# A change to a kernel

A Trainium2 kernel in Tile for eight cores. Each change is traced through the code before it is run; then its result is given, and at the end why.

## The inputs

From the reference program:

~~~python
kernel_name = 'mk_decoder_preln_d1_seqx_r4_11f102'
~~~

The reference program's inputs, by name, type and shape, before any split over the cores:

~~~text
x: bfloat16 [32, 256, 256]
ctx_1024: bfloat16 [32, 256, 256]
L0_attn_ln1_w: bfloat16 [256]
L0_attn_ln1_b: bfloat16 [256]
L0_attn_ln2_w: bfloat16 [256]
L0_attn_ln2_b: bfloat16 [256]
L0_attn_att_tmk: bfloat16 [1, 1, 256]
L0_attn_att_tmv: bfloat16 [1, 1, 256]
L0_attn_att_tmr: bfloat16 [1, 1, 256]
L0_attn_time_decay: bfloat16 [256]
L0_attn_time_first: bfloat16 [256]
L0_attn_Wk: bfloat16 [256, 256]
L0_attn_Wv: bfloat16 [256, 256]
L0_attn_Wr: bfloat16 [256, 256]
L0_attn_Wo: bfloat16 [256, 256]
L0_attn_ffn_tmk: bfloat16 [1, 1, 256]
L0_attn_ffn_tmr: bfloat16 [1, 1, 256]
L0_attn_Wkey: bfloat16 [1024, 256]
L0_attn_Wrec: bfloat16 [256, 256]
L0_attn_Wval: bfloat16 [256, 1024]
L0_ffn_U1: bfloat16 [256, 64]
L0_ffn_V1: bfloat16 [64, 1024]
L0_ffn_b1: bfloat16 [1024]
L0_ffn_U2: bfloat16 [1024, 64]
L0_ffn_V2: bfloat16 [64, 256]
L0_ffn_b2: bfloat16 [256]
~~~

## The kernel

This version passes the check below.

~~~python
import numpy as np
import concourse.bass as bass
from concourse import mybir
from concourse.masks import make_identity
F = mybir.ActivationFunctionType
A = mybir.AluOpType
X = mybir.AxisListType.X
BF = mybir.dt.bfloat16
FP = mybir.dt.float32
EPS = 1e-5
P = 128
NS = 4
T = 256
BIAS = {0: 20000, 1: 18000, 2: 12000, 3: 6000, 4: 0}
C = 256
CORES = ("core_a", "core_b", "hbm")
def input_shard_spec():
    return {"x": (CORES, None, None), "ctx_1024": (CORES, None, None)}
def _tables():
    p = np.arange(P)
    r = p // 16
    mask = np.zeros((1, 512), np.float32)
    mp = np.zeros((P, 7, 256), np.float32)
    for L in range(1, 8):
        mask[0, (8 + L) * 8:(8 + L) * 8 + L] = -1e18
        mask[0, 128 + L * 8:128 + L * 8 + 8 - L] = -1e18
        for c in range(P):
            mp[c, L - 1, 128 + c if c // 16 >= L else (8 - L) * 16 + c] = 1.0
    mask[0, 256:448] = mask[0, 0:192]
    e8 = np.zeros((P, 8), np.float32)
    e8[p, r] = 1.0
    return mask, mp.reshape(P, -1), e8
class Ap:
    def __init__(self, tile, steps, stand):
        self.tile, self.steps, self.stand = tile, steps, stand
    def _step(self, f, stand):
        return Ap(self.tile, self.steps + [f], stand)
    def __getitem__(self, k):
        try:
            st = self.stand[k]
        except IndexError:
            st = self.stand
        return self._step(lambda a: a[k], st)
    def rearrange(self, p, **kw):
        return self._step(lambda a: a.rearrange(p, **kw), self.stand.reshape(self.stand.shape[0], -1))
    def unsqueeze(self, d):
        return self._step(lambda a: a.unsqueeze(d), self.stand)
    def to_broadcast(self, sh):
        return self._step(lambda a: a.to_broadcast(sh), np.broadcast_to(np.int8(0), sh))
    @property
    def n(self):
        return max(1, self.stand.size // self.stand.shape[0]) if self.stand.ndim else 1
    def real(self):
        a = self.tile.real()
        for f in self.steps:
            a = f(a)
        return a
class Tl:
    def __init__(self, pool, shape, dt, kw, psum):
        self.pool, self.shape, self.dt, self.kw, self.psum = pool, shape, dt, kw, psum
        self.tag = (id(pool), kw.get("tag", kw["name"]))
        self.bufs = kw.get("bufs", pool.bufs)
        self._r = None
        self.left = 0
        self.free_at = 0.0
    def __getitem__(self, k):
        return Ap(self, [lambda a: a[k]], np.broadcast_to(np.int8(0), self.shape)[k])
    def real(self):
        if self._r is None:
            self._r = self.pool.pool.tile(self.shape, self.dt, **self.kw)
        return self._r
class Pl:
    def __init__(self, pool, bufs, psum=False):
        self.pool, self.bufs, self.psum = pool, bufs, psum
    def tile(self, shape, dt, **kw):
        return Tl(self, shape, dt, kw, self.psum)
class Op:
    pass
class Planner:
    HOP = 190
    def __init__(self):
        self.ops, self.last_w, self.readers, self.group = [], {}, {}, 0
    def add(self, eng, fn, outs, ins, dur, lat=0, table=None, dma=False):
        o = Op()
        o.eng, o.fn, o.dur, o.lat, o.table, o.group = eng, fn, dur, lat, table, self.group
        o.tiles, o.deps, o.succ = [], set(), []
        o.dma = dma
        for t in ins:
            o.deps.update(self.last_w.get(t, ()))
        for t in outs:
            rd, ws = self.readers.get(t, ()), self.last_w.get(t, [])
            o.deps.update(rd)
            if not (dma and t not in ins):
                o.deps.update(ws)
            else:
                o.deps.update(w for w in ws if not w.dma)
        o.deps.discard(o)
        for t in outs:
            self.last_w[t] = self.last_w.get(t, []) + [o] if dma else [o]
            self.readers[t] = []
        for t in ins:
            self.readers.setdefault(t, []).append(o)
        for t in set(outs) | set(ins):
            if isinstance(t, Tl):
                o.tiles.append(t)
                t.left += 1
        o.i = len(self.ops)
        self.ops.append(o)
        return o
    def plan(self, bias):
        ops = self.ops
        for o in ops:
            for d in o.deps:
                d.succ.append(o)
        for o in reversed(ops):
            o.cp = o.dur + o.lat + max((q.cp + (0 if q.eng == o.eng else self.HOP) for q in o.succ), default=0)
        prio = lambda o: o.cp + bias.get(o.group, 0)
        queues = {}
        for o in ops:
            for t in o.tiles:
                q = queues.setdefault(t.tag, [])
                if t not in q:
                    q.append(t)
        where = {t: (q, k) for q in queues.values() for k, t in enumerate(q)}
        for o in ops:
            o.need = len(o.deps)
            o.ready = 0.0
        cand = {}
        free, table, order = {}, [None], []
        for o in ops:
            if o.need == 0:
                cand.setdefault(o.eng, []).append(o)
        def slot_time(o):
            t0 = 0.0
            for t in o.tiles:
                q, k = where[t]
                if k >= t.bufs:
                    p = q[k - t.bufs]
                    for z in q[:k - t.bufs + 1]:
                        if z.left:
                            return None
                    t0 = max(t0, p.free_at)
            return t0
        n = 0
        while n < len(ops):
            best = None
            for e, cs in cand.items():
                f = free.get(e, 0.0)
                rs = []
                for o in cs:
                    st = slot_time(o)
                    if st is not None:
                        rs.append((max(o.ready, st), o))
                if not rs:
                    continue
                t = max(f, min(r for r, _ in rs))
                if best is None or t < best[0]:
                    best = (t, e, rs)
            assert best is not None, "no instruction can go"
            t, e, rs = best
            pick, pk = None, None
            for r, o in rs:
                if r <= t + 30:
                    sw = o.table is not None and o.table != table[0]
                    key = (prio(o) - (2500 if sw else 0), -o.i)
                    if pk is None or key > pk:
                        pick, pk, pr = o, key, max(r, t)
            o = pick
            d = o.dur
            if o.table is not None and o.table != table[0]:
                d += 1283
                table[0] = o.table
            o.start, end = pr, pr + d
            free[e] = end
            cand[e].remove(o)
            for tl in o.tiles:
                tl.left -= 1
                tl.free_at = max(tl.free_at, end + o.lat + self.HOP)
            for q in o.succ:
                q.need -= 1
                q.ready = max(q.ready, end + o.lat + (0 if q.eng == e else self.HOP))
                if q.need == 0:
                    cand.setdefault(q.eng, []).append(q)
            order.append(o)
            n += 1
        self.span = max(free.values())
        return order
def _real(a):
    return a.real() if isinstance(a, Ap) else a
class Rec:
    def __init__(self, plan, name, eng, dma=None):
        self.plan, self.name, self.eng = plan, name, eng
    def __getattr__(self, op):
        def call(*a, **kw):
            f = getattr(self.eng, op)
            aps = [v for v in list(a) + list(kw.values()) if isinstance(v, Ap)]
            out = kw["out"] if "out" in kw else a[0]
            ins = [v for v in aps if v is not out]
            acc = op == "matmul" and not kw.get("start")
            outs = [out.tile] if isinstance(out, Ap) else []
            dur, lat, table = self.cost(op, out, ins, a, kw)
            self.plan.add(self.name, lambda: f(*[_real(v) for v in a], **{k: _real(v) for k, v in kw.items()}),
                          outs, [v.tile for v in ins if not (op == "dma_start" and v.tile in outs)] + (outs if acc else []), dur, lat, table,
                          op == "dma_start")
        return call
    def cost(self, op, out, ins, a, kw):
        n = out.n if isinstance(out, Ap) else 256
        psum = any(v.tile.psum for v in ins)
        wide = any(v.tile.dt == FP and v.n > 8 for v in ins + ([out] if isinstance(out, Ap) else []))
        ptr = sum(v.n == 1 for v in ins)
        big = max([v.n for v in ins], default=n)
        if op == "dma_start":
            size = n * 256
            return (560, 1700 + size // 300, None) if self.name == "G" else (400, 1600 + size // 300, None)
        if self.name == "PE":
            return (25 if n <= 8 else 20 + 0.6 * n), 0, None
        if self.name == "S":
            f = [v for v in a if isinstance(v, F)][0]
            tab = {F.Exp: 0, F.Gelu_apprx_tanh: 11}.get(f)
            return (51 if psum else 93) + 0.833 * n + 93 * ptr, 0, tab
        if self.name == "G":
            if op == "memset":
                return 60, 0, None
            if any(v is A.pow for v in a):
                return 320 + 165 * n, 0, None
            return (70 + 2.25 * n if n > 8 else 165), 0, None
        if op == "tensor_tensor_scan":
            return 60 + 2.05 * n, 0, None
        if op == "reciprocal":
            return 50 + 6.3 * n, 0, None
        if op in ("bn_aggr", "memset"):
            return 75, 0, None
        if op in ("bn_stats", "tensor_reduce", "scalar_tensor_tensor"):
            return 66 + 1.04 * max(big, n), 0, None
        if op in ("tensor_scalar", "tensor_copy"):
            per = (0.52 if not wide else 1.04) if psum else (0.26 if not wide else 0.52)
            return 66 + per * n + 55 * ptr, 0, None
        return 66 + (1.04 if wide or psum else 0.525) * n, 0, None
def kernel(tc, ins, outs):
    nc = tc.nc
    plan = Planner()
    SD = Rec(plan, "S", nc.scalar)
    V, G, S, PE, D = (Rec(plan, n, e) for n, e in (("V", nc.vector), ("G", nc.gpsimd), ("S", nc.scalar), ("PE", nc.tensor), ("D", nc.sync)))
    lp = nc.allow_low_precision(reason="bf16 activations, fp32 accumulation")
    lp.__enter__()
    I = {k.replace("L0_attn_", "a_").replace("L0_ffn_", "f_"): v for k, v in ins.items()}
    x, ctx = I["x"], I["ctx_1024"]
    out = outs[0]
    from contextlib import ExitStack
    es = ExitStack()
    with es:
        cp = Pl(es.enter_context(tc.sbuf_pool(name="const", bufs=1)), 1)
        wk = Pl(es.enter_context(tc.sbuf_pool(name="work", bufs=2)), 2)
        pmm = Pl(es.enter_context(tc.psum_pool(name="pmm", bufs=1)), 1, True)
        turn = [0]
        def prep_tag(n=4):
            turn[0] = (turn[0] + 1) % n
            return ("res2", "res3", "wk2", "wk3")[turn[0]]
        drp = es.enter_context(tc.tile_pool(name="dr", bufs=2, space=bass.MemoryType.DRAM))
        dr = Pl(drp, 2)
        ident = cp.pool.tile([P, P], BF, name="ident")
        make_identity(nc, ident[:])
        wn = {}
        def load_w(nm):
            R, K = I[nm].shape
            if R * K > 65536:
                t = wk.tile([P, R // P, K], BF, name="n_" + nm, tag="pwb")
            else:
                t = cp.tile([P, R // P, K], BF, name="n_" + nm)
            D.dma_start(out=t[:], in_=I[nm].rearrange("(o p) k -> p o k", p=P))
            wn[nm] = t
        xts = []
        def load_x(s):
            xt = cp.tile([P, 2, C], BF, name=f"xt{s}")
            D.dma_start(out=xt[:], in_=x[s].rearrange("(i p) c -> p i c", p=P))
            xts.append(xt)
        rows = cp.tile([32, P], BF, name="rows")
        vec = {}
        nrow = 0
        load_x(0)
        for nm in ("a_Wk", "a_Wv", "a_Wr"):
            load_w(nm)
        for k, nm in enumerate(("a_ln1_w", "a_ln1_b", "a_ln2_w", "a_ln2_b", "a_att_tmk", "a_att_tmv", "a_att_tmr",
                                "a_ffn_tmk", "a_ffn_tmr", "a_time_decay", "a_time_first", "f_b1")):
            ap = I[nm]
            if len(ap.shape) == 3:
                ap = ap[0, 0]
            n = ap.shape[0] // P
            (SD if k % 2 else G).dma_start(out=rows[nrow:nrow + n, :], in_=ap.rearrange("(h p) -> h p", p=P))
            vec[nm] = (nrow, n)
            nrow += n
        for s in range(1, NS):
            load_x(s)
        load_w("a_Wo")
        cts = cp.tile([P, NS * 2, C], BF, name="cts")
        for s in range(NS):
            SD.dma_start(out=cts[:, 2 * s:2 * s + 2, :], in_=ctx[s].rearrange("(i p) c -> p i c", p=P))
        for nm in ("a_Wkey", "a_Wrec", "a_Wval"):
            load_w(nm)
        mask_d, mp_d, e8_d = (nc.inline_tensor(t, name=f"tbl{k}") for k, t in enumerate(_tables()))
        maskt = cp.tile([1, 512], BF, name="maskt")
        G.dma_start(maskt[:], mask_d[:])
        e8 = cp.tile([P, 8], BF, name="e8")
        G.dma_start(e8[:], e8_d[:])
        mpt = cp.tile([P, 7, 256], BF, name="mpt")
        G.dma_start(mpt[:], mp_d[:].rearrange("p (a b) -> p a b", a=7))
        u1 = cp.tile([P, 2, 64], BF, name="u1")
        D.dma_start(out=u1[:], in_=I["f_U1"].rearrange("(o p) k -> p o k", p=P))
        v1 = cp.tile([64, 1024], BF, name="v1")
        D.dma_start(out=v1[:], in_=I["f_V1"][:, :])
        u2 = cp.tile([P, 8, 64], BF, name="u2")
        D.dma_start(out=u2[:], in_=I["f_U2"].rearrange("(o p) k -> p o k", p=P))
        v2 = cp.tile([65, C], BF, name="v2")
        D.dma_start(out=v2[0:64, :], in_=I["f_V2"][:, :])
        D.dma_start(out=v2[64:65, :], in_=I["f_b2"].rearrange("(o p) -> o p", o=1))
        ones = cp.tile([1, P], BF, name="ones")
        V.memset(ones[:], 1.0)
        neghalf = cp.tile([P, 4], FP, name="neghalf")
        V.memset(neghalf[:], -0.5)
        pv = pmm.tile([P, 32], BF, name="pv", tag=prep_tag())
        PE.transpose(pv[:, :nrow], rows[:nrow, :], ident[:nrow, :nrow])
        vecs = cp.tile([P, 32], FP, name="vecs")
        V.tensor_copy(vecs[:, :nrow], pv[:, :nrow])
        def vc(nm, h):
            a, n = vec[nm]
            return vecs[:, a + h:a + h + 1]
        om = cp.tile([P, 5, 2], FP, name="om")
        a0 = vec["a_att_tmk"][0]
        V.tensor_scalar(om[:].rearrange("p a b -> p (a b)"), vecs[:, a0:a0 + 10], -1.0, 1.0, A.mult, A.add)
        wdec = cp.tile([P, 2], FP, name="wdec")
        a0 = vec["a_time_decay"][0]
        S.activation(wdec[:], vecs[:, a0:a0 + 2], F.Exp)
        V.tensor_scalar(wdec[:], wdec[:], -1.0, None, A.mult)
        uh = cp.tile([P, 2], FP, name="uh")
        a0 = vec["a_time_first"][0]
        V.tensor_scalar(uh[:], vecs[:, a0:a0 + 2], 0.5, None, A.mult)
        def wtrans(nm, c, k):
            t = wn[nm]
            R = t.shape[1]
            for o0 in range(0, R, 4):
                n = min(4, R - o0)
                ps = pmm.tile([P, 512], BF, name="wtp", tag=prep_tag(k))
                for o in range(n):
                    PE.transpose(ps[:, o * P:(o + 1) * P], t[:, o0 + o, c * P:(c + 1) * P], ident[:])
                yield o0 * P, ps, n * P
        W = {}
        def wpair(nm, mixi, mixname, k):
            R = wn[nm].shape[1] * P
            wa = cp.tile([P, 2, R], BF, name="wa_" + nm)
            wb = cp.tile([P, 2, R], BF, name="wb_" + nm)
            W[nm] = (wa, wb)
            for c in range(2):
                for c0, ps, n in wtrans(nm, c, k):
                    V.tensor_scalar(wa[:, c, c0:c0 + n], ps[:, :n], vc(mixname, c), None, A.mult)
                    S.activation(wb[:, c, c0:c0 + n], ps[:, :n], F.Copy, scale=om[:, mixi, c:c + 1])
        def wsingle(nm, K, scale, k):
            wa = cp.tile([P, K // P, wn[nm].shape[1] * P], BF, name="wt_" + nm)
            W[nm] = wa
            for c in range(K // P):
                for c0, ps, n in wtrans(nm, c, k):
                    if c % 2:
                        S.activation(wa[:, c, c0:c0 + n], ps[:, :n], F.Copy, scale=scale)
                    else:
                        V.tensor_scalar(wa[:, c, c0:c0 + n], ps[:, :n], scale, None, A.mult)
        cts2 = [cp.tile([P, 16, 2 * T], BF, name=f"ct{k}") for k in range(2)]
        def cprep(k):
            ct = cts2[k]
            for s in range(2):
                for h in range(2):
                    ps = pmm.tile([P, 512], BF, name="ctp", tag=prep_tag())
                    for i in range(2):
                        PE.transpose(ps[:, i * P:(i + 1) * P], cts[:, 4 * k + 2 * s + i, h * P:(h + 1) * P], ident[:])
                    S.activation(ct[:, 8 - h, s * T:(s + 1) * T], ps[:, :T], F.Copy)
            for j in range(1, 8):
                D.dma_start(out=ct[0:P - 16 * j, j - 1, :], in_=ct[16 * j:P, 8, :])
                D.dma_start(out=ct[P - 16 * j:P, j - 1, :], in_=ct[0:16 * j, 7, :])
            for L in range(1, 8):
                D.dma_start(out=ct[0:16 * L, 8 + L, :], in_=ct[0:16 * L, 8, :])
                D.dma_start(out=ct[16 * L:P, 8 + L, :], in_=ct[0:P - 16 * L, 8, :])
        wpair("a_Wk", 0, "a_att_tmk", 4)
        wpair("a_Wv", 1, "a_att_tmv", 4)
        wpair("a_Wr", 2, "a_att_tmr", 4)
        cprep(0)
        cprep(1)
        wsingle("a_Wo", 256, 0.5, 2)
        wpair("a_Wrec", 4, "a_ffn_tmr", 2)
        wpair("a_Wkey", 3, "a_ffn_tmk", 2)
        wsingle("a_Wval", 1024, 0.5, 2)
        def stats(src, nm):
            st = wk.tile([P, 2, 6], FP, name="st_" + nm)
            mv = wk.tile([P, 2, 2], FP, name="mv_" + nm)
            for i in range(2):
                V.bn_stats(st[:, i, :], src[:, i, :])
            for i in range(2):
                V.bn_aggr(mv[:, i, :], st[:, i, :])
            return mv
        def normed(src, mv, nm):
            rs = wk.tile([P, 2, 2], FP, name="rs_" + nm)
            mr = wk.tile([P, 2], FP, name="mr_" + nm)
            G.tensor_scalar(rs[:, 0, :], mv[:, :, 1], EPS, None, A.add)
            G.tensor_scalar(mr[:], mv[:, :, 0], -1.0, None, A.mult)
            G.tensor_tensor(rs[:, 0, :], rs[:, 0, :], neghalf[:, :2], A.pow)
            G.tensor_tensor(rs[:, 1, :], mr[:], rs[:, 0, :], A.mult)
            n = wk.tile([P, 2, C], BF, name="n_" + nm)
            for i in range(2):
                S.activation(n[:, i, :], src[:, i, :], F.Identity, bias=rs[:, 1, i:i + 1], scale=rs[:, 0, i:i + 1])
            return n
        def feat_major(n, nm, s):
            ps = pmm.tile([P, 2, T], BF, name="tp_" + nm, tag=f"wk{s}")
            for h in range(2):
                for i in range(2):
                    PE.transpose(ps[:, h, i * P:(i + 1) * P], n[:, i, h * P:(h + 1) * P], ident[:])
            return ps
        def chain(s):
            plan.group = s + 1
            xt = xts[s]
            mv = stats(xt, "1")
            rs = wk.tile([P, 2, 2], FP, name="rs1")
            V.tensor_scalar(rs[:, 0, :], mv[:, :, 1], EPS, None, A.add)
            V.tensor_scalar(rs[:, 1, :], mv[:, :, 1], 1.0 + EPS, EPS * EPS, A.mult, A.add)
            G.tensor_tensor(rs[:].rearrange("p a b -> p (a b)"), rs[:].rearrange("p a b -> p (a b)"), neghalf[:, :4], A.pow)
            nmr = wk.tile([P, 2], FP, name="nmr")
            V.scalar_tensor_tensor(nmr[:], mv[:, :, 0], -1.0, rs[:, 0, :], A.mult, A.mult)
            n0 = wk.tile([P, 2, C], BF, name="n0")
            n1 = wk.tile([P, 2, C], BF, name="n1")
            for i in range(2):
                V.tensor_scalar(n1[:, i, :], xt[:, i, :], mv[:, i, 0:1], rs[:, 1, i:i + 1], A.subtract, A.mult)
            ps = feat_major(n1, "1", s)
            h1 = wk.tile([P, 2, T + 2], BF, name="h1")
            for h in range(2):
                G.memset(h1[:, h, 0:2], 0.0)
                S.activation(h1[:, h, 2:], ps[:, h, :], F.Identity, bias=vc("a_ln1_b", h), scale=vc("a_ln1_w", h))
            def mixmm(ps, wab, hb, m0, N=P):
                for c in range(2):
                    PE.matmul(ps, lhsT=wab[0][:, c, m0:m0 + N], rhs=hb[:, c, 2:], start=c == 0, stop=False)
                    PE.matmul(ps, lhsT=wab[1][:, c, m0:m0 + N], rhs=hb[:, c, 1:T + 1], start=False, stop=c == 1)
            pk = pmm.tile([P, 2, T], FP, name="pk", tag=f"wk{s}")
            for m in range(2):
                mixmm(pk[:, m, :], W["a_Wk"], h1, m * P)
            ks = wk.tile([P, 2, T], FP, name="ks")
            S.activation(ks[:], pk[:], F.Copy)
            pvv = pmm.tile([P, 2, T], FP, name="pvv", tag=f"res{s}" if s < 2 else f"wk{s}")
            for m in range(2):
                mixmm(pvv[:, m, :], W["a_Wv"], h1, m * P)
            vs = wk.tile([P, 2, T], BF, name="vs")
            S.activation(vs[:], pvv[:], F.Copy)
            pr = pmm.tile([P, 2, T], FP, name="pr", tag=f"wk{s}")
            for m in range(2):
                mixmm(pr[:, m, :], W["a_Wr"], h1, m * P)
            thr = wk.tile([P, 2, T], BF, name="thr")
            S.activation(thr[:], pr[:], F.Tanh, scale=0.5)
            pp = wk.tile([P, 2, T + 1], FP, name="pp")
            G.memset(pp[:, :, 0:1], -1e38)
            for h in range(2):
                V.tensor_tensor_scan(pp[:, h, 1:], wdec[:, h:h + 1].to_broadcast([P, T]), ks[:, h, :], -1e38, A.add, A.max)
            z1 = wk.tile([P, 2, T], BF, name="z1")
            z2 = wk.tile([P, 2, T], BF, name="z2")
            z3 = wk.tile([P, 2, T], BF, name="z3")
            V.tensor_tensor(z1[:], pp[:, :, 0:T], pp[:, :, 1:], A.subtract)
            G.tensor_tensor(z2[:], ks[:], pp[:, :, 1:], A.subtract)
            G.tensor_tensor(z3[:], ks[:], pp[:, :, 0:T], A.subtract)
            e1, th, e2 = z1, z3, z2
            for h in range(2):
                S.activation(e1[:, h, :], z1[:, h, :], F.Exp, bias=wdec[:, h:h + 1])
                S.activation(th[:, h, :], z3[:, h, :], F.Tanh, bias=uh[:, h:h + 1], scale=0.5)
            S.activation(e2[:], z2[:], F.Exp)
            e2v = wk.tile([P, 2, T], BF, name="e2v")
            V.tensor_tensor(e2v[:], e2[:], vs[:], A.mult)
            ab = wk.tile([P, 2, 2, T + 2], BF, name="ab")
            G.memset(ab[:, :, :, 0:1], 0.0)
            for h in range(2):
                V.tensor_tensor_scan(ab[:, 0, h, 1:T + 1], e1[:, h, :], e2v[:, h, :], 0.0, A.mult, A.add)
                V.tensor_tensor_scan(ab[:, 1, h, 1:T + 1], e1[:, h, :], e2[:, h, :], 0.0, A.mult, A.add)
            s1 = wk.tile([P, 2, T], BF, name="s1")
            sv = wk.tile([P, 2, 2, T], BF, name="sv")
            V.tensor_scalar(s1[:], th[:], -0.5, 0.5, A.mult, A.add)
            V.tensor_scalar(sv[:, 1], th[:], 0.5, 0.5, A.mult, A.add)
            V.tensor_tensor(sv[:, 0], sv[:, 1], vs[:], A.mult)
            nd = wk.tile([P, 2, 2, T], BF, name="nd")
            for k in range(2):
                V.tensor_tensor(nd[:, k], ab[:, k, :, 0:T], s1[:], A.mult)
            V.tensor_tensor(nd[:], nd[:], sv[:], A.add)
            rd = wk.tile([P, 2, T], BF, name="rd")
            V.reciprocal(rd[:], nd[:, 1])
            V.tensor_scalar(thr[:], thr[:], 1.0, None, A.add)
            yy = wk.tile([P, 2, T], BF, name="yy")
            V.tensor_tensor(yy[:], nd[:, 0], thr[:], A.mult)
            V.tensor_tensor(yy[:], yy[:], rd[:], A.mult)
            for i in range(2):
                S.activation(n0[:, i, :], xt[:, i, :], F.Identity, bias=nmr[:, i:i + 1], scale=rs[:, 0, i:i + 1])
            res = pmm.tile([P, 2, C], FP, name="res", tag=f"res{s}")
            for i in range(2):
                for c in range(2):
                    PE.matmul(res[:, i, :], lhsT=yy[:, c, i * P:(i + 1) * P], rhs=W["a_Wo"][:, c, :], start=i + c == 0, stop=False, skip_group_check=True)
            PE.matmul(res[:], lhsT=ident[:], rhs=n0[:], start=False, stop=True, skip_group_check=True)
            mv = stats(res, "2")
            n2 = normed(res, mv, "2")
            ps = feat_major(n2, "2", s)
            h2 = wk.tile([P, 2, T + 2], BF, name="h2")
            for h in range(2):
                G.memset(h2[:, h, 0:2], 0.0)
                S.activation(h2[:, h, 2:], ps[:, h, :], F.Identity, bias=vc("a_ln2_b", h), scale=vc("a_ln2_w", h))
            prec = pmm.tile([P, 2, C], FP, name="prec", tag=f"wk{s}")
            for i in range(2):
                for c in range(2):
                    PE.matmul(prec[:, i, :], lhsT=h2[:, c, 2 + i * P:2 + (i + 1) * P], rhs=W["a_Wrec"][0][:, c, :], start=c == 0, stop=False)
                    PE.matmul(prec[:, i, :], lhsT=h2[:, c, 1 + i * P:1 + (i + 1) * P], rhs=W["a_Wrec"][1][:, c, :], start=False, stop=c == 1)
            thc = wk.tile([P, 2, C], BF, name="thc")
            S.activation(thc[:], prec[:], F.Tanh, scale=0.5)
            kk = []
            for g in range(4):
                pkk = pmm.tile([P, 2, T], FP, name="pkk", tag=f"wk{s}")
                for m in range(2):
                    mixmm(pkk[:, m, :], W["a_Wkey"], h2, (2 * g + m) * P)
                k2 = wk.tile([P, 2, T], BF, name=f"kk{g}")
                S.activation(k2[:], pkk[:], F.Relu)
                if g % 2:
                    S.activation(k2[:], k2[:], F.Square)
                else:
                    V.tensor_tensor(k2[:], k2[:], k2[:], A.mult)
                kk.append(k2)
            pkv = pmm.tile([P, 2, C], FP, name="pkv", tag=f"wk{s}")
            for c in range(8):
                for i in range(2):
                    PE.matmul(pkv[:, i, :], lhsT=kk[c // 2][:, c % 2, i * P:(i + 1) * P], rhs=W["a_Wval"][:, c, :],
                              start=c + i == 0, stop=c == 7, skip_group_check=True)
            gk = wk.tile([P, 2, C], BF, name="gk")
            V.scalar_tensor_tensor(gk[:], thc[:], 1.0, pkv[:], A.add, A.mult)
            PE.matmul(res[:], lhsT=ident[:], rhs=xt[:], start=False, stop=False, skip_group_check=True)
            PE.matmul(res[:], lhsT=ident[:], rhs=gk[:], start=False, stop=True, skip_group_check=True)
            mv = stats(res, "3")
            n3 = normed(res, mv, "3")
            ps = feat_major(n3, "3", s)
            qT = wk.tile([P, 2, T], BF, name="qT")
            V.tensor_copy(qT[:], ps[:])
            cseq = cts2[s // 2][:, :, (s % 2) * T:(s % 2 + 1) * T]
            sc = pmm.tile([P, 2, 256], FP, name="sc", tag=f"wk{s}")
            PE.matmul(sc[:], lhsT=ones[:], rhs=maskt[:], start=True, stop=True)
            for a in range(0, 24, 4):
                prod = wk.tile([P, 4, T], BF, name=f"prod{a}")
                t0, hq = (a, 1) if a < 16 else (a - 8, 0)
                V.tensor_tensor(prod[:], cseq[:, t0:t0 + 4, :], qT[:, hq:hq + 1, :].to_broadcast([P, 4, T]), A.mult)
                for e in range(4):
                    jj = a + e
                    k = jj if jj <= 16 else 40 - jj
                    for i in range(2):
                        PE.matmul(sc[:, i, k * 8:k * 8 + 8], lhsT=prod[:, e, i * P:(i + 1) * P], rhs=e8[:], start=False, stop=False, skip_group_check=True)
            nm = wk.tile([P, 2, 16], BF, name="nm")
            V.tensor_reduce(nm[:, :, 0:8], sc[:, :, 0:128].rearrange("p i (j r) -> p i r j", r=8), axis=X, op=A.max, negate=True)
            V.tensor_reduce(nm[:, :, 8:16], sc[:, :, 128:192].rearrange("p i (j r) -> p i r j", r=8), axis=X, op=A.max, negate=True)
            for i in range(2):
                PE.matmul(sc[:, i, 0:128], lhsT=ident[:], rhs=nm[:, i:i + 1, 0:8].to_broadcast([P, 16, 8]), start=False, stop=False, skip_group_check=True)
                PE.matmul(sc[:, i, 128:192], lhsT=ident[:], rhs=nm[:, i:i + 1, 8:16].to_broadcast([P, 8, 8]), start=False, stop=True, skip_group_check=True)
            pe = wk.tile([P, 2, 192], BF, name="pe")
            S.activation(pe[:], sc[:, :, 0:192], F.Exp, scale=0.25)
            sm = wk.tile([P, 2, 16], FP, name="sm")
            V.tensor_reduce(sm[:, :, 0:8], pe[:, :, 0:128].rearrange("p i (j r) -> p i r j", r=8), axis=X, op=A.add)
            V.tensor_reduce(sm[:, :, 8:16], pe[:, :, 128:192].rearrange("p i (j r) -> p i r j", r=8), axis=X, op=A.add)
            rsm = wk.tile([P, 2, 16], BF, name="rsm")
            V.reciprocal(rsm[:], sm[:])
            V.tensor_tensor(pe[:, :, 0:128].rearrange("p i (j r) -> p i j r", r=8), pe[:, :, 0:128].rearrange("p i (j r) -> p i j r", r=8),
                            rsm[:, :, 0:8].unsqueeze(2).to_broadcast([P, 2, 16, 8]), A.mult)
            V.tensor_tensor(pe[:, :, 128:192].rearrange("p i (j r) -> p i j r", r=8), pe[:, :, 128:192].rearrange("p i (j r) -> p i j r", r=8),
                            rsm[:, :, 8:16].unsqueeze(2).to_broadcast([P, 2, 8, 8]), A.mult)
            pem = pe[:, :, 72:128].rearrange("p i (l r) -> p i l r", r=8)[:, :, :, 0:7]
            V.tensor_tensor(pem, pem, pe[:, :, 143:192].rearrange("p i (l r) -> p i l r", r=7), A.add)
            pt = pmm.tile([P, 2, T], BF, name="pt", tag=f"wk{s}")
            for i in range(2):
                PE.transpose(pt[:, 0, i * P:(i + 1) * P], pe[:, i, 0:128], ident[:])
                PE.transpose(pt[0:8, 1, i * P:(i + 1) * P], pe[:, i, 128:136], ident[:])
            pu = wk.tile([P, 2, T], BF, name="pu")
            V.tensor_copy(pu[:, 0, :], pt[:, 0, :])
            S.activation(pu[0:8, 1, :], pt[0:8, 1, :], F.Copy)
            du = dr.tile([8, 17, T], BF, name="du")
            D.dma_start(out=du[:, 0:16, :].rearrange("r t k -> t r k"), in_=pu[:, 0, :])
            D.dma_start(out=du[:, 16, :], in_=pu[0:8, 1, :])
            pwa = wk.tile([P, 8, T], BF, name="pwa")
            pwb = wk.tile([P, 9, T], BF, name="pwb")
            D.dma_start(out=pwa[:], in_=du[:, 0:8, :].unsqueeze(1).to_broadcast([8, 16, 8, T]))
            D.dma_start(out=pwb[:], in_=du[:, 8:17, :].unsqueeze(1).to_broadcast([8, 16, 9, T]))
            V.tensor_tensor(pwa[:], pwa[:], cseq[:, 0:8, :], A.mult)
            for i in range(2):
                for t in range(8):
                    PE.matmul(res[:, i, P:2 * P], lhsT=pwa[:, t, i * P:(i + 1) * P], rhs=ident[:], start=False, stop=False, skip_group_check=True)
            V.tensor_tensor(pwb[:, 8, :], pwb[:, 8, :], cseq[:, 8, :], A.mult)
            V.tensor_tensor(pwb[:, 0:8, :], pwb[:, 0:8, :], cseq[:, 8:16, :], A.mult)
            for i in range(2):
                ts = slice(i * P, (i + 1) * P)
                PE.matmul(res[:, i, P:2 * P], lhsT=pwb[:, 0, ts], rhs=ident[:], start=False, stop=False, skip_group_check=True)
                PE.matmul(res[:, i, 0:P], lhsT=pwb[:, 8, ts], rhs=ident[:], start=False, stop=False, skip_group_check=True)
                for L in range(1, 8):
                    c0 = 16 * (8 - L)
                    PE.matmul(res[:, i, c0:], lhsT=pwb[:, L, ts], rhs=mpt[:, L - 1, c0:], start=False, stop=L == 7, skip_group_check=True)
            mv = stats(res, "4")
            n4 = normed(res, mv, "4")
            ps = feat_major(n4, "4", s)
            nT = wk.tile([P, 2, T], BF, name="nT")
            V.tensor_copy(nT[:], ps[:])
            pp1 = pmm.tile([P, 2, T], FP, name="pp1", tag=f"wk{s}")
            for c in range(2):
                PE.matmul(pp1[0:64, 0, :], lhsT=u1[:, c, :], rhs=nT[:, c, :], start=c == 0, stop=c == 1)
            p1 = wk.tile([64, T], BF, name="p1")
            S.activation(p1[:], pp1[0:64, 0, :], F.Copy)
            hh = []
            for g in range(4):
                ph = pmm.tile([P, 2, T], FP, name="ph", tag=f"wk{s}")
                h3 = wk.tile([P, 2, T], BF, name=f"hh{g}")
                for m in range(2):
                    f = 2 * g + m
                    PE.matmul(ph[:, m, :], lhsT=v1[:, f * P:(f + 1) * P], rhs=p1[:], start=m == 0, stop=True, skip_group_check=True)
                for m in range(2):
                    S.activation(h3[:, m, :], ph[:, m, :], F.Gelu_apprx_tanh, bias=vc("f_b1", 2 * g + m))
                hh.append(h3)
            pq = pmm.tile([P, 2, T], FP, name="pq", tag=f"wk{s}")
            for c in range(8):
                PE.matmul(pq[0:64, 0, :], lhsT=u2[:, c, :], rhs=hh[c // 2][:, c % 2, :], start=c == 0, stop=c == 7)
            q1 = wk.tile([65, T], BF, name="q1")
            G.memset(q1[64:65, :], 1.0)
            S.activation(q1[0:64, :], pq[0:64, 0, :], F.Copy)
            for i in range(2):
                PE.matmul(res[:, i, :], lhsT=q1[:, i * P:(i + 1) * P], rhs=v2[:], start=False, stop=True, skip_group_check=True)
            ot = wk.tile([P, 2, C], BF, name="ot")
            S.activation(ot[:], res[:], F.Copy)
            def send():
                incs[s] = cc.remote_dma_broadcast_einops(evs[s][:], ot[:].rearrange("p i c -> p (i c)").real(), remote_sem=cc.sems[s], repeat=PAT)
            def store():
                cc.wait_inc(cc.sems[s], incs[s], acquire=[evs[s][:]])
                for rk in range(8):
                    nc.sync.dma_start(out=out[rk * NS + s].rearrange("(i p) c -> p i c", p=P),
                                      in_=ev(s, rk).rearrange("p (i c) -> p i c", i=2))
            plan.add("G", send, [("ev", s)], [ot], 100, 6000)
            plan.add("D", store, [], [("ev", s)], 3200)
        incs = {}
        PAT = "R p f -> S R p f"
        evs = [drp.tile([8, P, 2 * C], BF, name=f"ev{s}", bufs=1) for s in range(NS)]
        def ev(s, rk):
            return evs[s][rk]
        for s in range(NS):
            chain(s)
        cc = es.enter_context(tc.collective(replica_groups=[list(range(8))], shared_outs=[e[:] for e in evs], sems=NS))
        es.enter_context(tc.manual_schedule())
        for o in plan.plan(BIAS):
            o.fn()
~~~

## The check

Each version is built for the chip and then run in the instruction-level simulator with its race detector on. The run must end, and the outputs must be finite and agree with the reference within bounds. A version can fail by a data race, a semaphore race, a deadlock, NaN or inf, wrong values, a read of memory that it has not written, or a refusal by the build. The simulator fills memory that was never written with NaN and refuses most reads of bytes that still belong to an earlier tile. Tile gives a tile its slot at its first write; tiles of one tag take their slots in the order in which the code first writes them, while other ready work may be reordered; a deadlock over slots is found when the kernel is built.

## Change 1, to the kernel above

~~~diff
--- before.py
+++ after.py
@@ -631,10 +631,10 @@
             plan.add("G", send, [("ev", s)], [ot], 100, 6000)
             plan.add("D", store, [], [("ev", s)], 3200)
         incs = {}
-        PAT = "R p f -> S R p f"
-        evs = [drp.tile([8, P, 2 * C], BF, name=f"ev{s}", bufs=1) for s in range(NS)]
+        PAT = "R p f -> S p R f"
+        evs = [cp.pool.tile([P, 8, 2 * C], BF, name=f"ev{s}") for s in range(NS)]
         def ev(s, rk):
-            return evs[s][rk]
+            return evs[s][:, rk, :]
         for s in range(NS):
             chain(s)
         cc = es.enter_context(tc.collective(replica_groups=[list(range(8))], shared_outs=[e[:] for e in evs], sems=NS))
~~~

### Trace

1. The diff, hunk by hunk.
 - `PAT` goes from `"R p f -> S R p f"` to `"R p f -> S p R f"`; it is used only in `send`.
 - `evs` goes from four DRAM tiles `[8, P, 512]` in `drp` to four tiles `[P, 8, 512]` BF in `cp.pool`, the SBUF pool "const", bufs 1, names ev0 to ev3.
 - `ev(s, rk)` goes from `evs[s][rk]` to `evs[s][:, rk, :]`.

2. Does the new indexing still match? For s=0, rk=0, `ev` gives `[128, 512]`, and `"p (i c) -> p i c"` with i=2 gives `[128, 2, 256]`, the shape of `out[rk * NS + s].rearrange("(i p) c -> p i c", p=P)`. For rk=3 the slice starts 3*1024 = 3072 bytes into the partition; for rk=7 it is bytes 7168 to 8191 of 8192. Dim 0 steps one partition and the rest stays inside the row. The slicing closes.

3. Who writes those bytes before the read? `send` broadcasts `ot` `[128, 512]` into `evs[s][:]`, and `store` first calls `cc.wait_inc(cc.sems[s], incs[s], acquire=[evs[s][:]])`. The planner key `("ev", s)` is a write of send and a read of store, so `incs[s]` exists when store is emitted. Each s has its own semaphore and tile. The order is unchanged by the diff. How the builder expands the pattern with p before R is not printed.

4. Is there room? Four tiles of 8*512*2 = 8192 bytes per partition add 32768 bytes. That growth is not small, so the pools are summed, per partition.

5. Const pool before the change. ident 256; five `n_` weights of 256x256 (65536 is not above the threshold) 5*1024 = 5120; xt0 to xt3 4096; rows 256; cts 4096; maskt 1024; e8 32 padded; mpt 3584; u1 256; v1 2048; u2 1024; v2 512; ones 256; neghalf, vecs, om, wdec, uh about 288. These make 22848. Transposed weights: Wk, Wv, Wr pairs 6144; Wrec pair 2048; Wkey pair (R=1024) 8192; Wo 1024; Wval 4096; together 21504. ct0 and ct1: 16*512*2 = 16384 each, 32768. Const total 77120.

6. Work pool, one slot of each tag. Statistics tiles about 640; n_2 to n_4 3072; n0, n1 2048; h1, h2 2112; ks 2048; vs, thr 2048; pp 2080; z1 to z3 3072; e2v 1024; ab 2080; s1 1024; sv, nd 4096; rd, yy 2048; thc 1024; kk0 to kk3 4096; gk, qT 2048; prod0 to prod20, six of 2048, 12288; nm, pe, sm, rsm 1024; pu 1024; pwa 4096; pwb 4608 (the raw Wkey and Wval of 4096 share this tag); nT 1024; p1 512; hh0 to hh3 4096; q1 512; ot 1024. Sum 64768; with bufs=2, 129536.

7. Total before: 77120 + 129536 = 206656 bytes. The Trainium skill's SBUF page gives 224 KiB active per partition and about 208 KiB usable, 212992 bytes, after the DMA-descriptor scratch. The passing kernel fits with 6336 bytes to spare, which agrees with it passing.

8. Total after: 206656 + 32768 = 239424 bytes. That is 26432 above the usable 212992, and 10048 above even the full 229376 of active memory.

9. Could slots be shared so that the sum overstates? Both pools are entered through `es` and stay open to the end of the kernel. The const pool's tiles have distinct names, hence distinct tags, and ev0 to ev3 are four more. The old `evs` lived in DRAM, so nothing in SBUF is given back; `dr` tiles `du` stay in DRAM. An error of a few hundred bytes in the small padded tiles cannot cover 26 KB. The overflow stands.

10. Weighing. The view, the planner keys and the wait per sequence hold on the printed lines. Whether the shared output of the collective may sit in SBUF is not printed and is not needed. The space overflow is independent of schedule and is met while the kernel is being built, before any simulated access. The forecast is a refusal by the build for lack of SBUF.

Verdict before the run: the build refuses it (chance of passing: 4 in 100).

### Result

The version was refused by the build.

~~~text
ValueError: Not enough space for pool "work" with 126.5 kb per partition, max_allocated=0 in MemoryType.SB. There was 100.53125 kb per partition left
Pool allocated at kernel.py:307
~~~

## Trying a fix

Steps 6 to 9 already found this overflow. The message's 126.5 kb is step 6's 129536 bytes for pool "work"; 100.53125 kb left is 102944, 160 below what steps 5 to 8 imply. The shortfall is 26592 bytes. Tags with successive uses can share slots, keeping ev0 to ev3 in SBUF.

~~~diff
--- before.py
+++ after.py
@@ -402,5 +402,5 @@
             G.tensor_tensor(rs[:, 0, :], rs[:, 0, :], neghalf[:, :2], A.pow)
             G.tensor_tensor(rs[:, 1, :], mr[:], rs[:, 0, :], A.mult)
-            n = wk.tile([P, 2, C], BF, name="n_" + nm)
+            n = wk.tile([P, 2, C], BF, name="n_" + nm, tag="n_n")
             for i in range(2):
                 S.activation(n[:, i, :], src[:, i, :], F.Identity, bias=rs[:, 1, i:i + 1], scale=rs[:, 0, i:i + 1])
@@ -538,5 +538,5 @@
             PE.matmul(sc[:], lhsT=ones[:], rhs=maskt[:], start=True, stop=True)
             for a in range(0, 24, 4):
-                prod = wk.tile([P, 4, T], BF, name=f"prod{a}")
+                prod = wk.tile([P, 4, T], BF, name=f"prod{a}", tag="prod")
                 t0, hq = (a, 1) if a < 16 else (a - 8, 0)
                 V.tensor_tensor(prod[:], cseq[:, t0:t0 + 4, :], qT[:, hq:hq + 1, :].to_broadcast([P, 4, T]), A.mult)
@@ -605,5 +605,5 @@
             for g in range(4):
                 ph = pmm.tile([P, 2, T], FP, name="ph", tag=f"wk{s}")
-                h3 = wk.tile([P, 2, T], BF, name=f"hh{g}")
+                h3 = wk.tile([P, 2, T], BF, name=f"hh{g}", tag=f"kk{g}")
                 for m in range(2):
                     f = 2 * g + m
~~~

Sharing saves 5*4096 bytes for prod, 4*2048 for hh with kk and 2*2048 for n_2 to n_4: 32768, exactly what the ev tiles added. Pool "work" falls to 96768 against 102944. Every new slot wait points forward in program order, so `slot_time` should find no deadlock, though chains overlap less. The remaining risk is the unprinted expansion of "S p R f" into an SBUF destination, which the overflow had hidden. Chance of passing: 77 in 100.

The patched version passed the check.

The run confirms that the shared slots fit and that the check accepts `"R p f -> S p R f"` with `evs` in SBUF; the patched version was not run on a chip. The patch cures the shortage. It gives up overlap: two slots serve six products, and `kk`/`hh` and the `n_` tiles queue together. By arithmetic `prod` and `hh` free 28672 bytes, enough without the `n_n` hunk; no run tested a hunk alone.

## Why change 1 failed

All SBUF pools open at one time must fit together in each partition, and each tag counts once per slot. The builder sets the limit; the Trainium skill's SBUF page gives about 208 KiB usable. Before the change the `evs` tiles were in DRAM and took none of this space.

On a chip. The build refuses this version, so no program exists and nothing reaches a chip.

The trace in hindsight. Step 8 decided it, resting on the sums of steps 5 and 6.

Two figures are slightly false. Step 7 has "6336 bytes to spare"; the message gives 102944 + 32768 - 129536 = 6176. Step 8 has "26432 above the usable 212992"; the shortfall is 26592. Both are 160 bytes off. If the limit is 212992, something outside the work pool that the sums leave out takes those 160 bytes; no printed line shows what it is. Step 9 allowed for an error of that size.

Step 3 left the expansion of the pattern open. The patched version keeps those lines and passes, so the check accepts them; the expansion itself is still not printed.

To carry over. When a buffer moves from DRAM to SBUF, add its bytes per partition, times its names and slots, to all pools open at the same time, and compare with the usable size before studying its indexing or waits.
